# Transposing the gathered expert rows by DMA on the Activation queue instead of on the PE, with the semaphores rewired to match

A Trainium2 kernel in raw Bass, reviewed for correctness before it was run.

## The reference

~~~python
import numpy as np
import jax
import jax.numpy as jnp
def _softmax(x, axis=-1):
    return jax.nn.softmax(x, axis=axis)
def _gelu(x):
    return jax.nn.gelu(x, approximate=True)
def _silu(x):
    return jax.nn.silu(x)
def _sigmoid(x):
    return jax.nn.sigmoid(x)
def _layernorm(x, axis=-1, eps=1e-05):
    m = jnp.mean(x, axis=axis, keepdims=True)
    v = jnp.var(x, axis=axis, keepdims=True)
    return (x - m) / jnp.sqrt(v + eps)
def _scatter_add(tgt, idx, src, axis=0):
    return tgt.at[idx].add(src)
def _segment_sum(src, seg, n):
    return jax.ops.segment_sum(src, seg, n)
kernel_name = 'mk_xattn_ffn_d1_seqx_r4_d55149'
def setup_inputs(seed: int=0):
    np.random.seed(seed)
    _w = jnp.asarray
    def _rec_inputs():
        import jax
        import jax.numpy as jnp
        _rk = jax.random.key(seed)
        x = 7.22e-05 + 1 * jax.random.normal(jax.random.fold_in(_rk, 1), (16, 128, 512), jnp.float32)
        _lenS = 128 - jax.random.randint(jax.random.fold_in(_rk, 7), (16,), 0, max(1, 128 // 4) + 1, jnp.int32)
        _lenS2 = 128 - jax.random.randint(jax.random.fold_in(_rk, 8), (16,), 0, max(1, 128 // 4) + 1, jnp.int32)
        _ctx_1024P = jax.random.normal(jax.random.fold_in(_rk, 11), (16, 16, 256), jnp.float32)
        _ctx_1024c = jax.random.dirichlet(jax.random.fold_in(_rk, 511), 0.3 * jnp.ones((16,), jnp.float32), (16, 128))
        _ctx_1024t = jnp.einsum('bsk,bkd->bsd', _ctx_1024c, _ctx_1024P)
        _ctx_1024t = _ctx_1024t * jax.lax.rsqrt(jnp.mean(jnp.square(_ctx_1024t)) + 1e-12) * 0.953939
        ctx_1024 = -1.39393e-06 + 0.999914 * (_ctx_1024t + 0.3 * jax.random.normal(jax.random.fold_in(_rk, 611), (16, 128, 256), jnp.float32))
        fside_BxSx2_0 = jax.random.uniform(jax.random.fold_in(_rk, 12), (16, 128, 2), jnp.float32, 0.0, 0.999707)
        return (x, ctx_1024, fside_BxSx2_0)
    x, ctx_1024, fside_BxSx2_0 = _rec_inputs()
    def _L0_xattn_setup():
        import jax, jax.numpy as jnp
        import numpy as np
        DIM = 512
        CTX_DIM = 256
        N_HEADS = 32
        HEAD_DIM = DIM // N_HEADS
        POS_DIM = 2
        B, N, CTXN = (2, 512, 512)
        ROPE_BASE = 10000.0
        def apply_axial_rope(x, pos):
            b, n, h, d = x.shape
            p = pos.shape[-1]
            dpa = d // p
            half = dpa // 2
            freqs = ROPE_BASE ** (-jnp.arange(half, dtype=x.dtype) / half)
            ang = pos[..., :, None] * freqs
            cos = jnp.cos(ang)[:, :, None, :, :]
            sin = jnp.sin(ang)[:, :, None, :, :]
            xr = x.reshape(b, n, h, p, half, 2)
            x1, x2 = (xr[..., 0], xr[..., 1])
            out = jnp.stack([x1 * cos - x2 * sin, x1 * sin + x2 * cos], axis=-1)
            return out.reshape(b, n, h, d)
        key = jax.random.key(seed)
        ks = jax.random.split(key, 8)
        x = jax.random.normal(ks[0], (B, N, DIM), jnp.float32)
        ctx = jax.random.normal(ks[1], (B, CTXN, CTX_DIM), jnp.float32)
        pos_map = jax.random.uniform(ks[2], (B, N, POS_DIM), jnp.float32)
        ctx_pos_map = jax.random.uniform(ks[3], (B, CTXN, POS_DIM), jnp.float32)
        Wq = jax.random.normal(ks[4], (DIM, DIM), jnp.float32) / np.sqrt(DIM)
        Wkv = jax.random.normal(ks[5], (CTX_DIM, 2 * DIM), jnp.float32) / np.sqrt(CTX_DIM)
        Wout = jax.random.normal(ks[6], (DIM, DIM), jnp.float32) / np.sqrt(DIM)
        bout = jnp.zeros((DIM,), jnp.float32)
        return {'x': x, 'ctx': ctx, 'pos_map': pos_map, 'ctx_pos_map': ctx_pos_map, 'Wq': Wq, 'Wkv': Wkv, 'Wout': Wout, 'bout': bout}
    _L0_xattn_all = _L0_xattn_setup()
    _L0_xattn_in = {k: v for k, v in _L0_xattn_all.items() if k in ('Wq', 'Wkv', 'Wout', 'bout')}
    del _L0_xattn_all
    def _L0_ffn_setup():
        import jax, jax.numpy as jnp
        import numpy as np
        B, S, H = (4, 512, 512)
        I, E, K = (352, 16, 2)
        def _swiglu(x, a, b, c):
            return jax.nn.silu(x @ a.T) * (x @ b.T) @ c.T
        key = jax.random.key(seed)
        ks = jax.random.split(key, 8)
        sc = 0.02
        return {'hidden_states': jax.random.normal(ks[0], (B, S, H), jnp.float32), 'gate_w': jax.random.normal(ks[1], (E, H), jnp.float32) * sc, 'bias': jnp.zeros((E,), jnp.float32), 'shared_w1': jax.random.normal(ks[2], (I, H), jnp.float32) * sc, 'shared_w3': jax.random.normal(ks[3], (I, H), jnp.float32) * sc, 'shared_w2': jax.random.normal(ks[4], (H, I), jnp.float32) * sc, 'w1': jax.random.normal(ks[5], (E, I, H), jnp.float32) * sc, 'w3': jax.random.normal(ks[6], (E, I, H), jnp.float32) * sc, 'w2': jax.random.normal(ks[7], (E, H, I), jnp.float32) * sc}
    _L0_ffn_all = _L0_ffn_setup()
    _L0_ffn_in = {k: v for k, v in _L0_ffn_all.items() if k in ('gate_w', 'bias', 'shared_w1', 'shared_w3', 'shared_w2', 'w1', 'w3', 'w2')}
    del _L0_ffn_all
    return {'x': x, 'ctx_1024': ctx_1024, 'fside_BxSx2_0': fside_BxSx2_0, 'L0_xattn_Wq': _L0_xattn_in['Wq'], 'L0_xattn_Wkv': _L0_xattn_in['Wkv'], 'L0_xattn_Wout': _L0_xattn_in['Wout'], 'L0_xattn_bout': _L0_xattn_in['bout'], 'L0_ffn_gate_w': _L0_ffn_in['gate_w'], 'L0_ffn_bias': _L0_ffn_in['bias'], 'L0_ffn_shared_w1': _L0_ffn_in['shared_w1'], 'L0_ffn_shared_w3': _L0_ffn_in['shared_w3'], 'L0_ffn_shared_w2': _L0_ffn_in['shared_w2'], 'L0_ffn_w1': _L0_ffn_in['w1'], 'L0_ffn_w3': _L0_ffn_in['w3'], 'L0_ffn_w2': _L0_ffn_in['w2']}
def reference(x, ctx_1024, fside_BxSx2_0, L0_xattn_Wq, L0_xattn_Wkv, L0_xattn_Wout, L0_xattn_bout, L0_ffn_gate_w, L0_ffn_bias, L0_ffn_shared_w1, L0_ffn_shared_w3, L0_ffn_shared_w2, L0_ffn_w1, L0_ffn_w3, L0_ffn_w2):
    import jax
    import jax.numpy as jnp
    def _L0_xattn_ref(x, ctx, pos_map, ctx_pos_map, Wq, Wkv, Wout, bout):
        import jax, jax.numpy as jnp
        import numpy as np
        DIM = 512
        CTX_DIM = 256
        N_HEADS = 32
        HEAD_DIM = DIM // N_HEADS
        POS_DIM = 2
        B, N, CTXN = (2, 512, 512)
        ROPE_BASE = 10000.0
        def apply_axial_rope(x, pos):
            b, n, h, d = x.shape
            p = pos.shape[-1]
            dpa = d // p
            half = dpa // 2
            freqs = ROPE_BASE ** (-jnp.arange(half, dtype=x.dtype) / half)
            ang = pos[..., :, None] * freqs
            cos = jnp.cos(ang)[:, :, None, :, :]
            sin = jnp.sin(ang)[:, :, None, :, :]
            xr = x.reshape(b, n, h, p, half, 2)
            x1, x2 = (xr[..., 0], xr[..., 1])
            out = jnp.stack([x1 * cos - x2 * sin, x1 * sin + x2 * cos], axis=-1)
            return out.reshape(b, n, h, d)
        b, n, _ = x.shape
        ctx_n = ctx.shape[1]
        q = (x @ Wq).reshape(b, n, N_HEADS, HEAD_DIM)
        k, v = jnp.split(ctx @ Wkv, 2, axis=-1)
        k = k.reshape(b, ctx_n, N_HEADS, HEAD_DIM)
        v = v.reshape(b, ctx_n, N_HEADS, HEAD_DIM)
        q = apply_axial_rope(q, pos_map)
        k = apply_axial_rope(k, ctx_pos_map)
        scale = 1.0 / np.sqrt(HEAD_DIM).astype(np.float32)
        logits = jnp.einsum('bqhd,bkhd->bhqk', q, k) * scale
        w = jax.nn.softmax(logits, axis=-1)
        attn = jnp.einsum('bhqk,bkhd->bqhd', w, v)
        attn = attn.reshape(b, n, N_HEADS * HEAD_DIM)
        return attn @ Wout + bout
    def _L0_ffn_ref(hidden_states, gate_w, bias, shared_w1, shared_w3, shared_w2, w1, w3, w2):
        import jax, jax.numpy as jnp
        import numpy as np
        B, S, H = (4, 512, 512)
        I, E, K = (352, 16, 2)
        def _swiglu(x, a, b, c):
            return jax.nn.silu(x @ a.T) * (x @ b.T) @ c.T
        orig_shape = hidden_states.shape
        x = hidden_states.reshape(-1, orig_shape[-1])
        T = x.shape[0]
        shared_output = _swiglu(x, shared_w1, shared_w3, shared_w2)
        logits = x @ gate_w.T
        scores = jax.nn.sigmoid(logits)
        routing_scores = scores + bias
        _, topk_idx = jax.lax.top_k(routing_scores, K)
        sel = jnp.take_along_axis(scores, topk_idx, axis=1)
        gating = sel / sel.sum(axis=-1, keepdims=True)
        combine = jnp.zeros((T, E), x.dtype).at[jnp.arange(T)[:, None], topk_idx].add(gating)
        routed_output = jnp.zeros_like(x)
        for e in range(E):
            y = _swiglu(x, w1[e], w3[e], w2[e])
            routed_output = routed_output + combine[:, e:e + 1] * y
        return (shared_output + routed_output).reshape(orig_shape)
    x = x + _L0_xattn_ref(_layernorm(x, axis=-1), ctx_1024, fside_BxSx2_0, fside_BxSx2_0, L0_xattn_Wq, L0_xattn_Wkv, L0_xattn_Wout, L0_xattn_bout)
    x = x + _L0_ffn_ref(_layernorm(x, axis=-1), L0_ffn_gate_w, L0_ffn_bias, L0_ffn_shared_w1, L0_ffn_shared_w3, L0_ffn_shared_w2, L0_ffn_w1, L0_ffn_w3, L0_ffn_w2)
    return x
_drawn_inputs = setup_inputs
def setup_inputs(seed=0):
    import zlib
    import numpy as np
    out = dict(_drawn_inputs(seed))
    spreads = {'L0_xattn_bout': (0.0, 0.1), 'L0_ffn_bias': (0.0, 2.0)}
    factors = {'L0_ffn_gate_w': 8.365}
    for name, (base, spread) in spreads.items():
        noise = np.random.default_rng([zlib.crc32(name.encode()), seed]).standard_normal(out[name].shape)
        drawn = base * np.exp(spread * noise) if base else spread * noise
        out[name] = jnp.asarray(drawn.astype(out[name].dtype))
    for name, factor in factors.items():
        out[name] = (out[name] * factor).astype(out[name].dtype)
    return out
~~~

## The kernel before

This version passed the check below.

Parts that the change does not touch are left out, as marked.

~~~python
from contextlib import ExitStack
from math import pi
import concourse.bass as bass
from concourse import mybir
F32 = mybir.dt.float32
F16 = mybir.dt.float16
U32 = mybir.dt.uint32
I32 = mybir.dt.int32
ACT = mybir.ActivationFunctionType
ALU = mybir.AluOpType
AX_X = mybir.AxisListType.X
P = 128
B = 16
DIM, CTX_DIM = 512, 256
KC, KCC = DIM // P, CTX_DIM // P
HEADS, HD = 32, 16
PAIRS = HEADS // 2
STACK = 4 * HD
CH = 4
NCH = HEADS // CH
HALF = HEADS // 2
RING = 4
PLACED = 8
SUB = 2
COUNTED, TABLED = 3, 10
ROT = HD // 2
E, TOPK = 16, 2
INNER = 352
W13 = 2 * INNER
ICH = [(0, P), (P, P), (2 * P, INNER - 2 * P)]
T = B * P
GROUPS = B * TOPK
LEAST = (T * TOPK) // (SUB * P)
TILES = LEAST + E - 1
SUBS = SUB * TILES
SHARED = B // SUB
EPS = 1e-5
SCALE = HD ** -0.5
W_SCALE = 2.0 ** 8
ROUND = float(3 << 22)
class TileSems:
    def __init__(self, sem):
        self.xT_loaded = [sem(f"xT_loaded{n}") for n in range(2)]
        self.xe_gathered = [sem(f"xe_gathered{n}") for n in range(2)]
        self.xeT_done = sem("xeT_done")
        self.xeT_ready = sem("xeT_ready")
        self.g_done = sem("g_done")
        self.u_done = sem("u_done")
        self.act_ready = sem("act_ready")
        self.hidden_ready = sem("hidden_ready")
        self.hT_done = sem("hT_done")
        self.hT_hi = sem("hT_hi")
        self.hT_lo = sem("hT_lo")
        self.y_done = sem("y_done")
        self.y_ready = sem("y_ready")
def build(nc, x, ctxT, pos, wq, wkv, wo, bout, gateT, gbias, s13, s2, e13, e2, out):
    with ExitStack() as stack:
        def sb(name, shape, dt=F32):
            return stack.enter_context(nc.sbuf_tensor(name, shape, dt))
        def ps(name, shape, dt=F32):
            return stack.enter_context(nc.psum_tensor(name, shape, dt))
        def sem(name):
            return stack.enter_context(nc.semaphore(name))
        xn2_dram = nc.dram_tensor("xn2_dram", [T, 2 * DIM], F16, kind="Internal").ap()
        xn2T_dram = nc.dram_tensor("xn2T_dram", [T, 2 * DIM], F16, kind="Internal").ap()
        stream = sb("stream", [P, B, DIM])
        used_twice = sb("used_twice", [P, 18 * DIM])
        wq16 = used_twice[:, 0:4 * DIM].bitcast(F16).rearrange("p (a c n) -> p a c n", a=2, c=KC)
        wkv16 = used_twice[:, 4 * DIM:8 * DIM].bitcast(F16).rearrange("p (a c n) -> p a c n", a=2, c=KCC)
        wo16 = used_twice[:, 8 * DIM:12 * DIM].bitcast(F16).rearrange("p (a c n) -> p a c n", a=2, c=KC)
# ... lines 71 to 76 left out
        ident = sb("ident", [P, P])
        ident16 = sb("ident16", [P, P], F16)
        before = sb("before", [P, P], F16)
        ones16 = sb("ones16", [P, P], F16)
        carrier_dve, carrier_pool = sb("carrier_dve", [P, 1]), sb("carrier_pool", [P, 2 * SUB + 1])
        minus_half = sb("minus_half", [P, 1])
        angle = sb("angle", [P, B, ROT])
# ... lines 84 to 154 left out
        wo_in = w2[:].rearrange("p b c n -> p (b c n)")[:, 0:KC * DIM].rearrange("p (c n) -> p c n", c=KC)
        from_at = sb("from_at", [P, 2, SUB], U32)
        to_at = sb("to_at", [P, 2, SUB], U32)
        W2N = len(ICH) * DIM
        each = 2 * (KC * W13 + W2N) // 2
# ... lines 160 to 163 left out
        split = {0: split_in(used_twice[:, 0:each]), 1: split_in(used_twice[:, each:2 * each]),
                 "shared": split_in(used_twice_too[:, 0:each])}
        xe = sb("xe", [P, 2, 2, DIM], F16)
        xeT = sb("xeT", [P, 2, 2, KC, P], F16)
        act_g = sb("act_g", [P, INNER])
        hidden = sb("hidden", [P, len(ICH) * P])
# ... lines 170 to 178 left out
        pv_sum = p_pv[:, 2 * P:3 * P]
        p_xT = p_tr[:].rearrange("p c t -> p (c t)").bitcast(F16).rearrange("p (a c t) -> p a c t", a=2, t=P)
        p_g, p_u, p_hT = p_qk[:, 0:INNER], p_sc[2][:, 0:INNER], p_v[:, 0:len(ICH) * P]
        p_y = p_sc
# ... lines 183 to 229 left out
        def p_scored(c):
            return p_sc[1 + c // 2 % 2 if c % 2 else 0]
        def later(b, n):
            return not isinstance(b, int) or b >= n
# ... lines 234 to 251 left out
        def pairs(body, eng, ahead=None, halves=False):
            kinds = ["shared"] * SHARED + ["routed"] * TILES + [None] * 2
            parts = [(u,) for u in range(SUB)] if halves else [()]
            def one(*args):
                for part in parts:
# ... lines 257 to 259 left out
            def two(r, base):
                for u in range(2):
                    one(r * 2 + (base + u), u, ["routed"] * 3)
            def one_if_used(j, *args):
                for part in parts:
                    if ahead and args[-1][2]:
                        with eng.If(count > j + (1 - SHARED)):
                            ahead(j, *args, *part)
                    body(j, *args, *part)
            def some_if_used(pairs_of):
                first, rest = pairs_of[0], pairs_of[1:]
                with eng.If(count > first[0] - SHARED):
                    one_if_used(*first)
                    if rest:
# ... lines 274 to 288 left out
        def _(sp):
# ... lines 290 to 316 left out
            def step(b, on):
# ... lines 318 to 320 left out
                if isinstance(b, int) and b == B - 1:
                    sp.wait_ge(xn2T_stored, 2 * 16)
                    for n in range(2):
                        sp.dma_start(xeT[:, n].rearrange("p a c t -> p (a c t)"), xn2T_dram[n * P:(n + 1) * P]).then_inc(sems.xT_loaded[n], 16)
            load_ctx(2, 0)
            load_ctx(3, 1)
# ... lines 327 to 332 left out
            def expert_of(j, kept):
                e = sp.value_load(tile_expert_i[0:1, bass.ds(j - SHARED, 1)], min_val=0, max_val=E - 1)
                new = {"cond": sp.value_load(tile_new[0:1, bass.ds(j - SHARED, 1)], min_val=0, max_val=1)} if kept else {}
                return e, new
            def load_weights(j, par, kept):
                e, new = expert_of(j, kept)
                done = split_no(j - 2) if kept else 1
                sp.wait_ge(lo13, done * KC)
                sp.dma_start(w13[:, par], e13[bass.ds(e, 1)].rearrange("o (c p) n -> p (o c) n", p=P), **new).then_inc(w13_loaded[par], 16)
# ... lines 342 to 344 left out
            FIRST = SHARED // 2
            def ahead(j, par, kinds):
                if kinds[0] == "routed" and kinds[2]:
                    load_weights(j + 2, par, True)
            def pair(j, par, kinds):
                if kinds[0] == "shared":
                    if j in (FIRST, FIRST + 1):
                        sp.wait_ge(experts_known, 3)
                        load_weights(j - FIRST + SHARED, par, False)
                    for u in range(SUB):
                        n = j * SUB + u
                        sp.wait_ge(sems.y_ready, n + 1)
                        sp.dma_start(out[n * P:(n + 1) * P], stream[:, n, :]).then_inc(out_stored, 16)
# ... lines 358 to 361 left out
        def _(pe):
# ... lines 363 to 371 left out
            PARTS = [(0, 0), (0, 1), (1, 0)]
# ... lines 373 to 386 left out
            def project_k(b, par, c):
                if c == 0:
                    pe.wait_ge(ctx_lo, b + 1)
                    if later(b, 1):
                        pe.wait_ge(turned_q, b * 3)
                    else:
                        pe.wait_ge(w_lo, KCC)
                mm = product(p_qk[:], ctx16[:, par], wkv16[:, :, :, 0:DIM], c, KCC - 1)
# ... lines 395 to 406 left out
            def stack_transpose(b, par, g):
                if g % 2:
                    pe.wait_ge(k_parts, b * 2 + 2)
                else:
                    pe.wait_ge(q_parts, b + 1)
                if g == 1 and later(b, 1):
# ... lines 413 to 415 left out
                for n in range(8):
                    h = g % 2 * HEADS + 2 * (8 * (g // 2) + n)
                    mm = pe.transpose(p_st[:, n, :], parts[:, h:h + 2, :].rearrange("p h k -> p (h k)"), ident16[:])
                mm.then_inc(stacked[g], 1)
            def scores(b, par, cc):
# ... lines 421 to 432 left out
            def negmax_transpose(b, par):
                pe.wait_ge(max_ready, b * NCH + NCH)
                pe.wait_ge(kT_ready[1], b + 1)
                pe.transpose(p_st[:, 0, :], negmax[:].rearrange("p a h -> p (a h)"), ident16[:]).then_inc(negT_done, 1)
            def shifted_scores(b, par, cc):
                if cc == 0:
                    pe.wait_ge(negT_ready, b + 1)
                else:
                    pe.wait_ge(exp_ready, b * NCH + (2 * cc - 1))
                for n in range(CH):
# ... lines 443 to 445 left out
                    for a in range(2):
                        rows, at = slice(a * STACK, (a + 1) * STACK), a * STACK + CH * cc + n
                        mm = pe.matmul(p_scored(2 * cc + a)[:, n * P:(n + 1) * P], ident16[rows, at:at + 1].broadcast_to([STACK, P]), negmaxT[rows, :], start=False, stop=True)
                mm.then_inc(shifted, 1)
            def weigh_values(b, par, i):
                if i == 0:
                    pe.wait_ge(v_ready, b + 1)
                    if later(b, 1):
                        pe.wait_ge(attn_ready, b * 2)
                    else:
                        pe.wait_ge(consts, 1)
                if i == 2:
# ... lines 458 to 473 left out
            def project_out(b, par, c):
                if c == 0:
                    pe.wait_ge(attnT_lo, b + 1)
                    if not later(b, 1):
                        pe.wait_ge(w_lo, KCC + 2 * KC)
                    last_v = B if isinstance(b, int) and b + 3 > B else b + 3
                    pe.wait_ge(v_ready, last_v)
                    if isinstance(b, int) and b + 3 > B:
# ... lines 482 to 485 left out
            def xn2_transpose(b, par):
                pe.wait_ge(xn2_lo, b + 1)
                last_xn = B if isinstance(b, int) and b + 4 > B else b + 4
                pe.wait_ge(xnT_lo, last_xn)
                if later(b, 1):
                    pe.wait_ge(logits_kept, b)
                for a in range(2):
                    for c in range(KC):
                        mm = pe.transpose(p_xT[:, a, c, :], xn2_parts[:, par, a, c * P:(c + 1) * P], ident16[:])
                mm.then_inc(xn2T_done, 1)
            def gate_logits(b, par):
# ... lines 497 to 516 left out
                on(-2, shifted_scores, 0)
                on(-3, project_out, 2)
                on(-3, project_out, 3)
                on(-2, shifted_scores, 1)
                on(-2, weigh_values, 0)
                on(-1, stack_transpose, 1)
                on(-2, shifted_scores, 2)
                on(-2, weigh_values, 1)
                on(0, project_k, 0)
                on(0, project_k, 1)
                on(-4, gate_logits)
                on(-1, stack_transpose, 0)
                on(-2, shifted_scores, 3)
                on(-2, spread_recip, 0)
                on(0, xn_transpose)
                on(-1, stack_transpose, 2)
                on(-1, scores, 0)
                on(-2, weigh_values, 2)
                on(-2, weigh_values, 3)
                on(0, project_v, 0)
                on(-1, stack_transpose, 3)
                on(-1, scores, 1)
                on(0, project_v, 1)
            pipeline(step, pe, 0, B + 3, 6, (B - 6) // 2, ahead=[xn_transpose])
            def rows_transpose(n, u, j):
                pe.wait_ge(sems.xe_gathered[u], (j - (SHARED - 1)) * 16)
                for a in range(2):
                    for c in range(KC):
                        mm = pe.transpose(p_xT[:, a, c, :], xe[:, u, a, c * P:(c + 1) * P], ident16[:])
                mm.then_inc(sems.xeT_done, 1)
            def gate_up(n, u, j, par, kind):
                if kind == "shared":
                    pe.wait_ge(sems.xT_loaded[u], j * 16 + 16)
                else:
                    pe.wait_ge(sems.xeT_ready, n - (B - 1))
                    pe.wait_ge(lo13, split_no(j) * KC)
                w = split["shared" if kind == "shared" else par][0]
                for p_out, at, done in ((p_g, 0, sems.g_done), (p_u, INNER, sems.u_done)):
                    for c in range(KC):
                        for x_part, w_part in PARTS:
                            mm = pe.matmul(p_out, xeT[:, u, x_part, c, :], w[:, w_part, c, at:at + INNER],
                                           start=(c == 0 and x_part + w_part == 0), stop=(c == KC - 1 and x_part == 1))
                    mm.then_inc(done, 1)
            def hidden_transpose(n):
                pe.wait_ge(sems.hidden_ready, n + 1)
                for c in range(len(ICH)):
                    mm = pe.transpose(p_hT[:, c * P:(c + 1) * P], hidden[:, c * P:(c + 1) * P], ident[:])
                mm.then_inc(sems.hT_done, 1)
            def down(n, u, j, par, kind):
                pe.wait_ge(sems.hT_hi, n + 1)
                pe.wait_ge(sems.hT_lo, n + 1)
                if later(n, 2):
                    pe.wait_ge(sems.y_ready, n - 1)
                if kind == "routed":
                    pe.wait_ge(lo2, split_no(j) * len(ICH))
                w = split["shared" if kind == "shared" else par][1]
                for c, (i, k) in enumerate(ICH):
                    for h_part, w_part in PARTS:
                        mm = pe.matmul(p_y[u][:], hiddenT[0:k, h_part, c, :], w[0:k, w_part, c, :],
# ... lines 576 to 578 left out
                pe.wait_ge(masks_ready, 1)
                pe.matmul(p_st32[:], before[:], mask16[:].rearrange("p g e -> p (g e)"), start=True, stop=False)
                for g in range(GROUPS - 1):
                    rest = GROUPS - 1 - g
                    pe.matmul(p_rank[:, g + 1:GROUPS, :], ones16[:],
                              mask16[:, g:g + 1, :].broadcast_to([P, rest, E]),
                              start=False, stop=(g == GROUPS - 2))
                for g in range(GROUPS):
                    mm = pe.matmul(p_total, ones16[:], mask16[:, g, :], start=(g == 0), stop=(g == GROUPS - 1))
                mm.then_inc(counted, 1)
            def place():
                pe.wait_ge(placed, GROUPS // PLACED + 1)
                for g in range(GROUPS):
                    pe.matmul(p_table, row_is[:, g, :], number_at[:, g].rearrange("p k t -> p (k t)"), start=(g == 0), stop=False)
                    mm = pe.matmul(p_table[:, SUBS:2 * SUBS], row_is[:, g, :], gate_lo_at[:, g, :], start=False, stop=(g == GROUPS - 1))
                mm.then_inc(table_made, 1)
            def pair(j, par, kinds):
                for u in range(SUB):
                    n = j * SUB + u
                    hidden_transpose(n)
                    if u == 0:
                        gate_up(n + 1, 1, j, par, kinds[0])
                    elif kinds[1]:
                        gate_up(n + 1, 0, j + 1, 1 - par, kinds[1])
                    if kinds[1] == "routed":
                        rows_transpose(n + 2, u, j + 1)
                    down(n, u, j, par, kinds[0])
                    if kinds[0] == "shared":
                        if n == COUNTED:
                            count()
                        if n == TABLED:
                            place()
            pe.wait_ge(logits_kept, B)
            pe.wait_ge(turned_q, B * 3)
            pe.wait_ge(exp_ready, B * NCH)
            pe.wait_ge(lo13, KC)
            pe.wait_ge(lo2, len(ICH))
            gate_up(0, 0, 0, 0, "shared")
            pairs(pair, pe)
        @block.scalar
        def _(act):
            def xnT_copy(b, par):
                act.wait_ge(xnT_done, b + 1)
                if later(b, 1):
                    act.wait_ge(q_done, b)
                act.copy(xnT[:, 0], p_tr[:]).then_inc(xnT_hi, 1)
            def v_copy(b, par):
                act.wait_ge(v_done, b + 1)
                if later(b, 2):
                    act.wait_ge(pv_done, b * 4 - 4)
                act.activation(v_part[:, par], p_v[:].rearrange("p (m a d) -> p m a d", a=2, d=HD), ACT.Copy, scale=1 / W_SCALE).then_inc(v_ready, 1)
            def q_high(b, par):
                act.wait_ge(q_rot, b + 1)
                if later(b, 1):
                    act.wait_ge(stacked[0], b)
                    act.wait_ge(stacked[2], b)
                act.copy(parts[:, 0:HEADS, 0:HD], rot[:, 0:DIM].rearrange("p (h d) -> p h d", d=HD)).then_inc(q_hi, 1)
            def k_high(b, par):
                act.wait_ge(k_rot, b + 1)
                if later(b, 1):
                    act.wait_ge(stacked[1], b)
                    act.wait_ge(stacked[3], b)
                act.copy(parts[:, HEADS:2 * HEADS, 0:HD], rot[:, DIM:2 * DIM].rearrange("p (h d) -> p h d", d=HD)).then_inc(k_hi, 1)
            def qT_copy(b, par, half):
                act.wait_ge(stacked[2 * half], b + 1)
                if later(b, 1):
                    act.wait_ge(shifted, b * (NCH // 2) - (2 - 2 * half))
                act.copy(qT[:, 8 * half:8 * half + 8, :], p_st[:]).then_inc(qT_ready[half], 1)
            def kT_copy(b, par):
                act.wait_ge(stacked[3], b + 1)
                if later(b, 1):
                    act.wait_ge(shifted, b * (NCH // 2))
                act.copy(kT[:, 8:16, :], p_st[:]).then_inc(kT_ready[1], 1)
            def exp(b, par, c):
                act.wait_ge(shifted, b * (NCH // 2) + (c // 2 + 1))
# ... lines 654 to 656 left out
            def summed_v_copy(b, par, half):
                act.wait_ge(pv_done, b * 4 + (2 * half + 2))
                if later(b, 1):
                    act.wait_ge(attn_ready, b * 2 - 1 + half)
                act.copy(summed_v[:, half], p_pv[:, 0:3 * P]).then_inc(summed_v_kept, 1)
            def attnT_high(b, par):
                act.wait_ge(attn_ready, b * 2 + 2)
                if later(b, 1):
                    act.wait_ge(wo_done, b)
                act.copy(attnT[:, 0], attn_rows).then_inc(attnT_hi, 1)
            def xn2T_copy(b, par):
                act.wait_ge(xn2T_done, b + 1)
                if later(b, 1):
                    act.wait_ge(gate_done, b)
                    act.wait_ge(xn2T_stored, b * 16)
                act.copy(xn2T[:], p_xT).then_inc(xn2T_ready, 1)
            def xn2_high(b, par):
                act.wait_ge(ln2_step, b * 5 + 5)
                if later(b, 1):
                    act.wait_ge(xn2_stored, b * 16)
                if later(b, 2):
                    act.wait_ge(xn2T_done, b - 1)
                act.copy(xn2_parts[:, par, 0], xn2[:, par]).then_inc(xn2_hi, 1)
            def ctx_high(b, par):
                act.wait_ge(ctx_loaded, b * 16 + 16)
                if later(b, 2):
                    act.wait_ge(k_done, b - 1)
                    act.wait_ge(v_done, b - 1)
                act.copy(ctx16[:, par, 0], ctx_sb[:, par]).then_inc(ctx_hi, 1)
            def weights_high(to, rows, chunks, loaded):
                act.wait_ge(loaded, 16)
                for c in range(chunks):
                    act.activation(to[:, 0, c], rows[:, c], ACT.Copy, scale=W_SCALE).then_inc(w_hi, 1)
            def split_shared():
                act.wait_ge(w_shared, 3 * 16)
                act.wait_ge(shifted, B * (NCH // 2))
                for c in range(KC):
                    act.activation(split["shared"][0][:, 0, c], w13[:, 0, c], ACT.Copy, scale=W_SCALE).then_inc(hi13, 1)
                for c, (i, k) in enumerate(ICH):
                    act.activation(split["shared"][1][0:k, 0, c], w2[0:k, 0, c], ACT.Copy, scale=W_SCALE).then_inc(hi2, 1)
            def keep_logits(b, par):
                act.wait_ge(gate_done, b + 1)
# ... lines 699 to 716 left out
                on(-3, exp, 4)
                on(-3, summed_v_copy, 0)
                on(-5, keep_logits)
                on(-3, exp, 5)
                on(-2, qT_copy, 0)
                on(-3, exp, 6)
                on(-3, exp, 7)
                on(-1, xnT_copy)
                on(-2, qT_copy, 1)
                on(-3, summed_v_copy, 1)
                on(-4, xn2_high)
                on(-1, k_high)
                on(-2, kT_copy)
                on(-3, attnT_high)
                if isinstance(b, int) and b == 1:
                    weights_high(wo16, wo_in, KC, w_o)
                if isinstance(b, int) and b == 2:
                    act.wait_ge(w_late, 2 * 16)
                    act.activation(gate16[:, 0], gate_sb[:], ACT.Copy, scale=W_SCALE).then_inc(gate_parts, 1)
                if isinstance(b, int) and b == B + 2:
                    split_shared()
            pipeline(step, act, 0, B + 4, 6, (B - 6) // 2, ahead=[ctx_high, xnT_copy])
            act.wait_ge(logits_kept, B)
            act.activation(score[:], logits[:], ACT.Exp, scale=-1.0).then_inc(gate_exp, 1)
            def xeT_copy(n, u):
                act.wait_ge(sems.xeT_done, n - (B - 1))
                act.wait_ge(sems.u_done, n - 1)
                act.copy(xeT[:, u], p_xT).then_inc(sems.xeT_ready, 1)
            def gate_act(n):
                act.wait_ge(sems.g_done, n + 1)
                if later(n, 1):
                    act.wait_ge(sems.hidden_ready, n)
                act.activation(act_g[:], p_g, ACT.Silu, scale=1 / W_SCALE).then_inc(sems.act_ready, 1)
            def hT_high(n):
                act.wait_ge(sems.hT_done, n + 1)
                if later(n, 1):
                    act.wait_ge(sems.y_done, n)
                act.copy(hiddenT[:, 0], p_hT.rearrange("p (c t) -> p c t", t=P)).then_inc(sems.hT_hi, 1)
            def w13_high(j, par, c):
                if c == 0:
                    if isinstance(j, int) and j == SHARED:
                        act.wait_ge(table_made, 1)
                    act.wait_ge(w13_loaded[par], (j - SHARED - par) * 8 + 16)
                    act.wait_ge(sems.u_done, (j - 1) * SUB)
                act.activation(split[par][0][:, 0, c], w13[:, par, c], ACT.Copy, scale=W_SCALE).then_inc(hi13, 1)
            def w2_high(j, par, c):
                if c == 0:
                    act.wait_ge(w2_loaded[par], (j - SHARED - par) * 16 + 32)
                    act.wait_ge(sems.y_done, (j - 1) * SUB)
                k = ICH[c][1]
                act.activation(split[par][1][0:k, 0, c], w2[0:k, par, c], ACT.Copy, scale=W_SCALE).then_inc(hi2, 1)
            def load_rows(n, u):
                act.wait_ge(sems.u_done, n - 1)
                act.dma_start(xeT[:, u].rearrange("p a c t -> p (a c t)"), xn2T_dram[n * P:(n + 1) * P]).then_inc(sems.xT_loaded[u], 16)
            act.wait_ge(xn2T_stored, B * 16)
            gate_act(0)
            def pair(j, par, kinds):
                n = j * SUB
                split_next = kinds[1] == "routed"
                hT_high(n)
                if split_next:
                    w13_high(j + 1, 1 - par, 0)
                    w13_high(j + 1, 1 - par, 1)
                gate_act(n + 1)
                if split_next:
                    w13_high(j + 1, 1 - par, 2)
                    w13_high(j + 1, 1 - par, 3)
                if kinds[1] == "shared":
                    load_rows(n + 2, 0)
                elif kinds[1]:
                    xeT_copy(n + 2, 0)
                hT_high(n + 1)
                if split_next:
                    w2_high(j + 1, 1 - par, 0)
                    w2_high(j + 1, 1 - par, 1)
                if kinds[1]:
                    gate_act(n + 2)
                if split_next:
                    w2_high(j + 1, 1 - par, 2)
                if kinds[1] == "shared":
                    load_rows(n + 3, 1)
                elif kinds[1]:
                    xeT_copy(n + 3, 1)
            pairs(pair, act)
        @block.vector
        def _(dve):
            def ln(step, per, at, b, rows, stats, mv, rstd_ready, rstd, to, part):
                base = b * per + at
                if part == "stats":
                    dve.bn_stats(stats[:], rows).then_inc(step, 1)
                    dve.wait_ge(step, base + 1)
                    dve.memset(carrier_dve[:], 0.0)
                    dve.bn_aggr(mv[:], stats[:]).then_inc(step, 1)
                    dve.wait_ge(step, base + 2)
                    dve.tensor_scalar(mv[:, 1:2], mv[:, 1:2], EPS, None, ALU.add).then_inc(step, 1)
                else:
                    dve.wait_ge(rstd_ready, b + 1)
                    dve.tensor_scalar(to, rows, mv[:, 0:1], rstd[:, 0:1], ALU.subtract, ALU.mult).then_inc(step, 1)
            def row(b):
                return stream[:, bass.ds(b, 1), :].rearrange("p o d -> p (o d)")
            def ln1_stats(b, par):
                if not later(b, 2):
                    dve.wait_ge(x_early, b * 16 + 16)
                else:
                    dve.wait_ge(x_late, 16)
                ln(ln1_step, 4, 0, b, row(b), stats1, mv1, rstd1_ready, rstd1, xn[:], "stats")
            def ln1_norm(b, par):
# ... lines 824 to 900 left out
            def split_shared():
                dve.wait_ge(w_shared, 3 * 16)
                for c in range(KC):
                    dve.wait_ge(hi13, c + 1)
                    w13_low(split["shared"], 0, c)
                for c in range(len(ICH)):
                    dve.wait_ge(hi2, c + 1)
                    w2_low(split["shared"], 0, c)
            dve.wait_ge(x_early, 16)
            ln1_stats(0, 0)
# ... lines 911 to 983 left out
            def hT_low(n):
                dve.wait_ge(sems.hT_hi, n + 1)
                dve.tensor_tensor(hiddenT[:, 1], p_hT.rearrange("p (c t) -> p c t", t=P), hiddenT[:, 0], ALU.subtract).then_inc(sems.hT_lo, 1)
            def y_take(n, u, j, par, kind):
                dve.wait_ge(sems.y_done, n + 1)
                if kind == "shared":
                    if not later(n, 1):
                        dve.wait_ge(out_stored, 16)
                    dve.scalar_tensor_tensor(row(n), p_y[u][:], W_SCALE ** -2, row(n), ALU.mult, ALU.add).then_inc(sems.y_ready, 1)
                else:
                    q = n - B
                    if later(j, SHARED + 2):
                        dve.wait_ge(y_added, (j - (SHARED + 1)) * (SUB * 16))
                    dve.tensor_scalar(ye[:, par, u], p_y[u][:], gate_at[:, bass.ds(q, 1)], None, ALU.mult).then_inc(sems.y_ready, 1)
            hidden_make(0)
# ... lines 999 to 1035 left out
            def tiles_make():
                dve.wait_ge(counted, 1)
                rows = SUB * P
                then(dve.tensor_scalar(tiles_of[:], p_total, 1 / rows, (rows - 1) / rows - 0.5 + 0.5 / rows, ALU.mult, ALU.add))
                then(dve.tensor_scalar(tiles_of[:], tiles_of[:], ROUND, -ROUND, ALU.add, ALU.add))
# ... lines 1041 to 1050 left out
            def slots_make():
                then(dve.scalar_tensor_tensor(work[:], each_e(first_slot[:], GROUPS), float(SUB * P), p_rank, ALU.mult, ALU.add))
                then(dve.tensor_tensor(work[:], work[:], mask[:], ALU.mult))
                then(dve.tensor_reduce(slot[:], work[:], AX_X, ALU.add))
# ... lines 1055 to 1101 left out
            def pair(j, par, kinds):
                for u, split_next, before_hidden, after_hidden in ((0, w13_next, (0, 1), (2, 3)), (1, w2_next, (0, 1), (2,))):
                    n = j * SUB + u
                    hT_low(n)
                    if kinds[1] == "routed":
                        split_next(j + 1, 1 - par, before_hidden)
                    if kinds[0] == "shared":
                        beside(n, 0)
                    if u == 0 or kinds[1]:
                        hidden_make(n + 1)
                    if kinds[1] == "routed":
                        split_next(j + 1, 1 - par, after_hidden)
                    if kinds[0] == "shared":
                        beside(n, 1)
                    y_take(n, u, j, par, kinds[0])
            pairs(pair, dve)
        @block.gpsimd
        def _(pool):
# ... lines 1120 to 1131 left out
            pool.memset(ident[:], 0.0).then_inc(cleared, 1)
            pool.memset(ident16[:], 0.0).then_inc(cleared, 1)
            pool.wait_ge(cleared, 3)
            for m in (ident, ident16):
                pool.affine_select(out=m[:], in_=m[:], compare_op=ALU.not_equal, fill=1.0, base=0,
                                   pattern=[[-1, P]], channel_multiplier=1).then_inc(cleared, 1)
# ... lines 1138 to 1186 left out
            def attnT_low(b, par):
                pool.wait_ge(attnT_hi, b + 1)
                pool.tensor_tensor(attnT[:, 1], attn_rows, attnT[:, 0], ALU.subtract).then_inc(attnT_lo, 1)
            def xn2_low(b, par):
                pool.wait_ge(xn2_hi, b + 1)
                pool.tensor_tensor(xn2_parts[:, par, 1], xn2[:, par], xn2_parts[:, par, 0], ALU.subtract).then_inc(xn2_lo, 1)
            pool.wait_ge(w_bout, 16)
            def step(b, on):
                on(-1, rstd1_make)
                on(-5, xn2_low)
                on(-2, k_low)
                on(-4, attnT_low)
                on(-2, k_double)
                on(-2, q_low)
                on(-2, q_double)
                on(-1, bias_add)
                on(0, ctx_low)
                on(-4, rstd2_make)
            pipeline(step, pool, 0, B + 4, 6, (B - 6) // 2, ahead=[rstd1_make, ctx_low])
            def gather(j, par, u):
                q = (j - SHARED) * SUB + u
                pool.tensor_copy(from_at[:, par, u:u + 1], from_rows[:, bass.ds(q, 1)]).then_inc(from_copied, 1)
                pool.wait_ge(from_copied, q + 1)
                if later(j, SHARED + 1):
                    pool.wait_ge(sems.xeT_done, (j - SHARED) * SUB + (u - 1))
                pool.tensor_tensor(carrier_pool[:, u:u + 1], minus_half[:], minus_half[:], ALU.mult)
                pool.indirect_dma_start(out=xe[:, u].rearrange("p a d -> p (a d)"), out_offset=None, in_=xn2_dram,
                                        in_offset=bass.IndirectOffsetOnAxis(ap=from_at[:, par, u:u + 1], axis=0)).then_inc(sems.xe_gathered[u], 16)
            def ahead(j, par, kinds, u):
                if kinds[0] == "routed" and kinds[2]:
                    gather(j + 2, par, u)
            def add_rows(j, par, u):
                q = (j - SHARED) * SUB + u
                pool.tensor_copy(to_at[:, par, u:u + 1], to_rows[:, bass.ds(q, 1)]).then_inc(to_copied, 1)
                pool.wait_ge(to_copied, q + 1)
                pool.wait_ge(sems.y_ready, j * SUB + (u + 1))
                if u or later(j, SHARED + 1):
                    pool.wait_ge(y_added, q * 16)
                pool.tensor_tensor(carrier_pool[:, SUB + u:SUB + u + 1], minus_half[:], minus_half[:], ALU.mult)
                pool.indirect_dma_start(out=out, out_offset=bass.IndirectOffsetOnAxis(ap=to_at[:, par, u:u + 1], axis=0),
                                        in_=ye[:, par, u], in_offset=None, compute_op=ALU.add).then_inc(y_added, 16)
            def pair(j, par, kinds, u):
                if kinds[0] == "shared":
                    if j == SHARED - 2:
                        if u == 0:
                            pool.wait_ge(table_ready, 2)
                            pool.wait_ge(xn2_stored, B * 16 + 16)
                        gather(SHARED, 0, u)
                    if j == SHARED - 1:
                        gather(SHARED + 1, 1, u)
                        if u:
                            pool.wait_ge(out_stored, (B + 1) * 16)
                else:
                    add_rows(j, par, u)
            used = pairs(pair, pool, ahead=ahead, halves=True)
            pool.wait_ge(y_added, used * (SUB * 16))
            pool.tensor_tensor(carrier_pool[:, 2 * SUB:2 * SUB + 1], minus_half[:], minus_half[:], ALU.mult)
def kernel(**inputs):
    import numpy as np
# ... lines 1246 to 1263 left out
    args = {k: nc.dram_tensor(k, v.shape, mybir.dt.from_np(v.dtype), kind="ExternalInput").ap() for k, v in arrays.items()}
    out = nc.dram_tensor("out", (T + P, DIM), F32, kind="ExternalOutput").ap()
# ... lines 1266 to 1269 left out
~~~

## The change

The routed tiles need their gathered rows turned from token-major `xe` into the channel-major `xeT` that `gate_up` consumes. The change drops the eight PE transposes and the ScalarE copy out of PSUM, and issues one fp16 SBUF-to-SBUF DMA transpose per half tile from the Activation queue. Completion counts on `xT_loaded[u]`, the semaphore that shared tiles already use, so `gate_up` has one wait rule for both kinds. `xeT_done` and `xeT_ready` disappear, and PE and ScalarE time is freed.

~~~diff
--- before.py
+++ after.py
@@ -41,10 +41,8 @@
 class TileSems:
     def __init__(self, sem):
         self.xT_loaded = [sem(f"xT_loaded{n}") for n in range(2)]
         self.xe_gathered = [sem(f"xe_gathered{n}") for n in range(2)]
-        self.xeT_done = sem("xeT_done")
-        self.xeT_ready = sem("xeT_ready")
         self.g_done = sem("g_done")
         self.u_done = sem("u_done")
         self.act_ready = sem("act_ready")
         self.hidden_ready = sem("hidden_ready")
@@ -537,19 +535,11 @@
                 on(-1, stack_transpose, 3)
                 on(-1, scores, 1)
                 on(0, project_v, 1)
             pipeline(step, pe, 0, B + 3, 6, (B - 6) // 2, ahead=[xn_transpose])
-            def rows_transpose(n, u, j):
-                pe.wait_ge(sems.xe_gathered[u], (j - (SHARED - 1)) * 16)
-                for a in range(2):
-                    for c in range(KC):
-                        mm = pe.transpose(p_xT[:, a, c, :], xe[:, u, a, c * P:(c + 1) * P], ident16[:])
-                mm.then_inc(sems.xeT_done, 1)
             def gate_up(n, u, j, par, kind):
-                if kind == "shared":
-                    pe.wait_ge(sems.xT_loaded[u], j * 16 + 16)
-                else:
-                    pe.wait_ge(sems.xeT_ready, n - (B - 1))
+                pe.wait_ge(sems.xT_loaded[u], j * 16 + 16)
+                if kind == "routed":
                     pe.wait_ge(lo13, split_no(j) * KC)
                 w = split["shared" if kind == "shared" else par][0]
                 for p_out, at, done in ((p_g, 0, sems.g_done), (p_u, INNER, sems.u_done)):
                     for c in range(KC):
@@ -599,10 +589,8 @@
                     if u == 0:
                         gate_up(n + 1, 1, j, par, kinds[0])
                     elif kinds[1]:
                         gate_up(n + 1, 0, j + 1, 1 - par, kinds[1])
-                    if kinds[1] == "routed":
-                        rows_transpose(n + 2, u, j + 1)
                     down(n, u, j, par, kinds[0])
                     if kinds[0] == "shared":
                         if n == COUNTED:
                             count()
@@ -737,12 +725,12 @@
                     split_shared()
             pipeline(step, act, 0, B + 4, 6, (B - 6) // 2, ahead=[ctx_high, xnT_copy])
             act.wait_ge(logits_kept, B)
             act.activation(score[:], logits[:], ACT.Exp, scale=-1.0).then_inc(gate_exp, 1)
-            def xeT_copy(n, u):
-                act.wait_ge(sems.xeT_done, n - (B - 1))
+            def rows_turn(n, u, j):
+                act.wait_ge(sems.xe_gathered[u], (j - (SHARED - 1)) * 16)
                 act.wait_ge(sems.u_done, n - 1)
-                act.copy(xeT[:, u], p_xT).then_inc(sems.xeT_ready, 1)
+                act.dma_start_transpose(xeT[:, u].rearrange("p a c t -> p (a c) t"), xe[:, u].rearrange("p a d -> p (a d)")).then_inc(sems.xT_loaded[u], 16)
             def gate_act(n):
                 act.wait_ge(sems.g_done, n + 1)
                 if later(n, 1):
                     act.wait_ge(sems.hidden_ready, n)
@@ -783,9 +771,9 @@
                     w13_high(j + 1, 1 - par, 3)
                 if kinds[1] == "shared":
                     load_rows(n + 2, 0)
                 elif kinds[1]:
-                    xeT_copy(n + 2, 0)
+                    rows_turn(n + 2, 0, j + 1)
                 hT_high(n + 1)
                 if split_next:
                     w2_high(j + 1, 1 - par, 0)
                     w2_high(j + 1, 1 - par, 1)
@@ -795,9 +783,9 @@
                     w2_high(j + 1, 1 - par, 2)
                 if kinds[1] == "shared":
                     load_rows(n + 3, 1)
                 elif kinds[1]:
-                    xeT_copy(n + 3, 1)
+                    rows_turn(n + 3, 1, j + 1)
             pairs(pair, act)
         @block.vector
         def _(dve):
             def ln(step, per, at, b, rows, stats, mv, rstd_ready, rstd, to, part):
@@ -1207,9 +1195,9 @@
                 q = (j - SHARED) * SUB + u
                 pool.tensor_copy(from_at[:, par, u:u + 1], from_rows[:, bass.ds(q, 1)]).then_inc(from_copied, 1)
                 pool.wait_ge(from_copied, q + 1)
                 if later(j, SHARED + 1):
-                    pool.wait_ge(sems.xeT_done, (j - SHARED) * SUB + (u - 1))
+                    pool.wait_ge(sems.xT_loaded[u], j * 16)
                 pool.tensor_tensor(carrier_pool[:, u:u + 1], minus_half[:], minus_half[:], ALU.mult)
                 pool.indirect_dma_start(out=xe[:, u].rearrange("p a d -> p (a d)"), out_offset=None, in_=xn2_dram,
                                         in_offset=bass.IndirectOffsetOnAxis(ap=from_at[:, par, u:u + 1], axis=0)).then_inc(sems.xe_gathered[u], 16)
             def ahead(j, par, kinds, u):
~~~

## The check

The check is the build for the chip, then a run in the instruction-level simulator with its race detector on. The run must end, and the outputs must be finite and agree with the reference within bounds. The ways it can end:

A. it passes
B. a data race: two accesses to the same memory (SBUF, PSUM or DRAM) that nothing orders, a PSUM bank conflict among them
C. a semaphore race: a wait that different increments can meet, or an increment or clear that is not ordered with a wait and can change what the wait sees
D. deadlock or hang: instructions wait on each other for ever, whether the build finds the cycle, the simulator stops, or the run times out
E. NaN or inf turns up in an output or on the way
F. wrong values: finite, but they differ from the reference by more than the check allows
G. a read of memory that was never written or still holds another tile's data, or an access out of bounds
H. the build refuses the kernel: no space, an operand or instruction that the hardware rules do not allow, or a check of the builder such as low-precision accumulation
I. the chip stops the program with an error

## The review, before the run

**Counts on `xT_loaded[u]`.** Shared pairs j = 0..7 add 16 each per u: the SP loads serve j = 0 and `load_rows` serves j = 1..7, giving 128. The first `rows_turn` (pair 7, for j = 8) takes it to 144. `gate_up` for j = 8 waits for `j * 16 + 16` = 144, and every later j adds 16. The largest value is about 39·16 = 624, below what `y_added` can already reach.

**One DMA in flight per semaphore.** `rows_turn(n, u, j)` waits `sems.u_done, n - 1`, so `gate_up(n-2)` has finished. That call itself waited for the previous count of `xT_loaded[u]`. Increments of two DMAs therefore cannot mix in one wait. The first routed turn of each half also follows the last `load_rows` this way (u_done 15 and 16).

**`xeT[:, u]`.** Its previous reader is `gate_up(n-2)`, closed by the same `u_done` wait. Its next reader waits on `xT_loaded[u]`. Safe.

**`xe[:, u]`.** The gather writes it, and `act.wait_ge(sems.xe_gathered[u], (j - (SHARED - 1)) * 16)` asks 16 for j = 8 and 32 for j = 9. Before reuse, `pool.wait_ge(sems.xT_loaded[u], j * 16)` asks 144 for gather 9, which is exactly turn 8 complete. Gather 10 asks 160, which is turn 9. Safe.

**`from_at[:, par, u]`.** It is rewritten for gather j before that gather's wait. Gather j-1 on the same Pool stream already waited for turn j-2, which waited for gather j-2. The old transitive protection survives.

**Deadlock.** In pair 7 the Pool's gather 9 waits for Activation's turn 8, which needs gather 8 (Pool pair 6) and u_done 15 and 16. In pair j, turn j+1 needs gather j+1, issued in Pool pair j-1 after turn j, which belongs to Activation pair j-1. Every edge points to an earlier pair or an earlier place in the pair. The second turn needs `gate_up(n+1)`, which PE issues before it needs anything from that turn.

**Conditional tail.** With L the last used pair, Activation pair L still turns L+1. The gather for L+1 was issued in pair L-1 because `count > j + (1 - SHARED)` tests whether L is used. No wait is left without its increment.

The u = 1 turn for L+1 has no waiter if L+1 is unused. The old `xeT_copy` was synchronous, so this loose DMA is new. It writes only `xeT`, which nothing reads afterwards. No later write to that half and no clear of the semaphore is shown.

**PSUM.** The change only removes PE writes and ScalarE reads of `p_xT`. No new bank pair appears.

**Transpose rules.** The Trainium skill's DMA page asks for a HWDGE issuer, a 2-byte dtype, an SBUF destination, partitions in multiples of 16 and 32-byte alignment. Activation, fp16 and 128 partitions satisfy the first four. The slice offset u·2048 bytes is a multiple of 32; the base depends on the allocator.

The same page warns that two transposing streams in flight corrupt each other. Here only Activation transposes; the Pool gather is a plain indirect DMA.

**Layout and numerics.** The input is `[128, 1024]` with column (a, c, p). The output is `[128, 8, 128]`, indexed p, (a c), t. If block k of 128 columns lands in `out[:, k, :]`, this equals the old `xeT[:, u, a, c, :]`. The move is a bit-exact copy, so the high and low fp16 parts are unchanged.

**Least trusted place.** It is the `act.dma_start_transpose(...)` line itself: whether the builder takes an SBUF source with a three-dimensional output, and whether it splits the 1024 columns block-major. No visible line proves either, but the view is shaped for exactly that reading. The unwaited last turn comes second.

A 64%, B 4%, C 4%, D 3%, E 1%, F 8%, G 2%, H 13%, I 1%.

Forecast: A

## The result

The version failed with a semaphore race.

~~~text
SemaphoreRace: The program ends on core 0 but no engine of the core is ordered after these semaphore increments. Wait for each on core 0 before the program ends (a plain Pool drain also waits for Pool's own DMAs):
  semaphore $196 xT_loaded1: Activation (I-6056) (incremented it to 448)
~~~

## The repair

A later version passed the same check. Against the failing version:

~~~diff
--- before.py
+++ after.py
@@ -723,18 +723,19 @@
                     act.activation(gate16[:, 0], gate_sb[:], ACT.Copy, scale=W_SCALE).then_inc(gate_parts, 1)
                 if isinstance(b, int) and b == B + 2:
                     split_shared()
             pipeline(step, act, 0, B + 4, 6, (B - 6) // 2, ahead=[ctx_high, xnT_copy])
             act.wait_ge(logits_kept, B)
             act.activation(score[:], logits[:], ACT.Exp, scale=-1.0).then_inc(gate_exp, 1)
             def rows_turn(n, u, j):
                 act.wait_ge(sems.xe_gathered[u], (j - (SHARED - 1)) * 16)
                 act.wait_ge(sems.u_done, n - 1)
+                act.nop()
                 act.dma_start_transpose(xeT[:, u].rearrange("p a c t -> p (a c) t"), xe[:, u].rearrange("p a d -> p (a d)")).then_inc(sems.xT_loaded[u], 16)
             def gate_act(n):
                 act.wait_ge(sems.g_done, n + 1)
                 if later(n, 1):
                     act.wait_ge(sems.hidden_ready, n)
                 act.activation(act_g[:], p_g, ACT.Silu, scale=1 / W_SCALE).then_inc(sems.act_ready, 1)
             def hT_high(n):
                 act.wait_ge(sems.hT_done, n + 1)
                 if later(n, 1):
@@ -779,19 +780,25 @@
                     w2_high(j + 1, 1 - par, 1)
                 if kinds[1]:
                     gate_act(n + 2)
                 if split_next:
                     w2_high(j + 1, 1 - par, 2)
                 if kinds[1] == "shared":
                     load_rows(n + 3, 1)
                 elif kinds[1]:
                     rows_turn(n + 3, 1, j + 1)
-            pairs(pair, act)
+                else:
+                    for u in range(SUB):
+                        act.nop().then_inc(sems.xT_loaded[u], 16)
+            used = pairs(pair, act)
+            for u in range(SUB):
+                act.wait_ge(sems.xT_loaded[u], used * 16 + (SHARED + 1) * 16)
+            act.nop()
         @block.vector
         def _(dve):
             def ln(step, per, at, b, rows, stats, mv, rstd_ready, rstd, to, part):
                 base = b * per + at
                 if part == "stats":
                     dve.bn_stats(stats[:], rows).then_inc(step, 1)
                     dve.wait_ge(step, base + 1)
                     dve.memset(carrier_dve[:], 0.0)
                     dve.bn_aggr(mv[:], stats[:]).then_inc(step, 1)
~~~

## Which parts matter

Each of these was run through the same check:

- only the part of the repair at lines 732 to 732 (from `act.dma_start_transpose(xeT[:, u].rearrange("p a c t -> p (a c) t"), x`) of the failing version: failed with a semaphore race, as before
- only the part of the repair at lines 788 to 788 (from `pairs(pair, act)`) of the failing version: passed the check

## Why

The fault is the last DMA transpose of half 1. Nobody waits for its completion before the program ends. The call is `rows_turn(n + 3, 1, j + 1)`, and its DMA ends in `.then_inc(sems.xT_loaded[u], 16)`.

The value in the message can be counted out. The eight shared pairs bring `xT_loaded[1]` to 8·16 = 128. The turn for tile j then brings it to (j + 1)·16. The reported 448 is 28·16, so it belongs to the turn for tile 27, the twentieth turn (tiles 8 to 27).

Turns run one tile ahead. Activation issues the turn for j + 1 inside pair j whenever `kinds[1]` is "routed", whether or not tile j + 1 turns out to be used. So the last pair that ran was L = 26, which means 19 used routed tiles.

There are two kinds of wait on that semaphore that could cover it:

- `gate_up` for half 1 of tile 27 would ask for 27·16 + 16 = 448. PE issues it as `gate_up(n + 1, 1, j, par, kinds[0])` in pair 27, which never runs.
- The gather for tile 27 asks only for `j * 16` = 432. The gather for tile 28 would ask for 448. It belongs to `ahead` in pair 26, under `eng.If(count > j + (1 - SHARED))`, which is 19 > 19 and false.

So the increment to 448 has no waiter, and the tool says so: "no engine of the core is ordered after these semaphore increments". `xT_loaded0` is not listed because PE, in pair 26, still runs `gate_up(n + 1, 0, j + 1, 1 - par, kinds[1])`. That call waits for 448 on half 0.

The version before also left its last `xeT_ready` increment for half 1 without a `gate_up`, yet it passed. There the increment came from an `act.copy`, not from a DMA. That the checker treats the two differently is an inference from these two runs.

In the repair, the hunk at `pairs(pair, act)` removes the fault. Run alone it passed. Its wait asks for `used * 16 + (SHARED + 1) * 16`, which with 19 used tiles is 304 + 144 = 448. Activation stays until the DMA has completed, so this cures the fault and does not merely hide the report.

The `else` branch serves the case that all 31 tiles are used. Pair 38 then issues no turn, the count stops at 624, and the wait asks for 31·16 + 144 = 640. The two `act.nop().then_inc(sems.xT_loaded[u], 16)` make up the missing 16 on each half. By this count that branch is not entered at 19 used tiles, so the passing run did not exercise it.

The `act.nop()` before `act.dma_start_transpose` has nothing to do with the fault. Alone it failed as before, and without it the other hunk passed.

Within the passing hunk the lines were not run separately. Whether the final `act.nop()` is needed to carry the wait is not settled. The wait on half 0 looks redundant by the count above, but leaving it out is not run.

## On a chip

The output should not suffer, since by the code nothing reads that half of `xeT` afterwards. Nothing then guarantees that the transfer into SBUF and its semaphore increments land before the program ends; the Trainium skill's DMA page wants a DMA's semaphore to be 0 at first use, so a late increment could upset a following program. No run or page shows this happening, and the Pool's final wait on `y_added` probably leaves the transfer time to land.

## The review in hindsight

The review found the cause and chose another letter. It wrote "The u = 1 turn for L+1 has no waiter if L+1 is unused" and that "this loose DMA is new". It then dismissed it with "It writes only `xeT`, which nothing reads afterwards."

That step asked whether the data could be damaged and whether a later clear of the semaphore was shown. It assumed, without checking, that a completion increment may stay outstanding when the program ends. Its count, "No wait is left without its increment", was right but covers one direction; when the next sentence named a DMA increment without a wait, the review did not take that as a fault in itself.

The kernel gave the hint. The Pool ends with `pool.wait_ge(y_added, used * (SUB * 16))` and one more instruction, a deliberate wait for its last DMAs. Activation ended with a bare `pairs(pair, act)` after the change had given it DMAs that run past the last used tile. Tile L + 1 is unused by definition of L, so the case arises whenever fewer than 31 tiles are used. C deserved far more than 4%.

## What to carry to other kernels

When a compute instruction is replaced by a DMA, count its semaphore in both directions: every wait needs its increments, and the last increment of every DMA needs a wait before the program ends (for Pool's own DMAs a plain Pool drain also serves). Prefetch that runs one trip past a data-dependent end is a likely place for a leftover, as here, and each half or parity has to be counted separately. A final wait must hold for every trip count, including the full one where the prefetch is not issued.
